# Delta-rule pipeline: Gram products moved from PSUM bank 5 to bank 2, with new PE waits and a reordered PE and DVE step

A Trainium2 kernel in raw Bass, reviewed for correctness before it was run.

## The reference

~~~python
import numpy as np
import jax
import jax.numpy as jnp
def _softmax(x, axis=-1):
    return jax.nn.softmax(x, axis=axis)
def _gelu(x):
    return jax.nn.gelu(x, approximate=True)
def _silu(x):
    return jax.nn.silu(x)
def _sigmoid(x):
    return jax.nn.sigmoid(x)
def _layernorm(x, axis=-1, eps=1e-05):
    m = jnp.mean(x, axis=axis, keepdims=True)
    v = jnp.var(x, axis=axis, keepdims=True)
    return (x - m) / jnp.sqrt(v + eps)
def _scatter_add(tgt, idx, src, axis=0):
    return tgt.at[idx].add(src)
def _segment_sum(src, seg, n):
    return jax.ops.segment_sum(src, seg, n)
kernel_name = 'mk_prb_d2_jaxref_r8_6b1a92'
def setup_inputs(seed: int=0):
    np.random.seed(seed)
    _w = jnp.asarray
    def _L0_attn_setup():
        import jax, jax.numpy as jnp
        import numpy as np
        H = 256
        HK = 16
        HV = 32
        DK = 128
        DV = 128
        KDIM = HK * DK
        VDIM = HV * DV
        CONV_DIM = 2 * KDIM + VDIM
        KSIZE = 4
        KV_RATIO = HV // HK
        EPS = 1e-06
        T = 128
        def _l2norm(x):
            return x * jax.lax.rsqrt(jnp.sum(x * x, axis=-1, keepdims=True) + 1e-06)
        key = jax.random.key(seed)
        ks = jax.random.split(key, 8)
        s = lambda k, shape, sc=0.02: jax.random.normal(k, shape, jnp.float32) * sc
        return dict(hidden_states=jax.random.normal(ks[0], (1, T, H), jnp.float32), W_qkvz=s(ks[1], (H, 2 * KDIM + 2 * VDIM)), W_ba=s(ks[2], (H, 2 * HV)), conv_w=s(ks[3], (CONV_DIM, KSIZE), 0.2), dt_bias=jax.random.normal(ks[4], (HV,), jnp.float32) * 0.1, A_log=jnp.log(jax.random.uniform(ks[5], (HV,), jnp.float32, minval=0.01, maxval=16.0)), norm_w=jnp.ones((DV,), jnp.float32), W_out=s(ks[6], (VDIM, H)))
    _L0_attn_in = _L0_attn_setup()
    def _L0_ffn_setup():
        import jax, jax.numpy as jnp
        import numpy as np
        E, R, K = (8, 8, 2)
        D, F = (256, 1024)
        B, S = (2, 256)
        SCALING = 16.0 / 8.0
        def act(x):
            return jax.nn.gelu(x, approximate=True)
        key = jax.random.key(seed)
        ks = jax.random.split(key, 12)
        return {'hidden_states': jax.random.normal(ks[0], (B, S, D), jnp.float32), 'W_r': jax.random.normal(ks[1], (E, D), jnp.float32) * 0.02, 'b_r': jnp.zeros((E,), jnp.float32), 'W1': jax.random.normal(ks[2], (F, D), jnp.float32) * 0.02, 'b1': jnp.zeros((F,), jnp.float32), 'W2': jax.random.normal(ks[3], (D, F), jnp.float32) * 0.02, 'b2': jnp.zeros((D,), jnp.float32), 'A1': jax.random.normal(ks[4], (E, R, D), jnp.float32) * 0.02, 'B1': jax.random.normal(ks[5], (F, R) * 1 + ()).reshape(1, F, R).repeat(1, 0) * 0.0 + jax.random.normal(ks[5], (E, F, R), jnp.float32) * 0.02, 'A2': jax.random.normal(ks[6], (E, R, F), jnp.float32) * 0.02, 'B2': jax.random.normal(ks[7], (E, D, R), jnp.float32) * 0.02}
    _L0_ffn_in = _L0_ffn_setup()
    def _L1_attn_setup():
        import jax, jax.numpy as jnp
        import numpy as np
        from jax import lax
        B, L, H = (2, 512, 256)
        NH = 16
        DK = H // NH
        C = 64
        EPS = 1e-05
        N_LAYER = 24
        def _gla_chunk(q, k, v, gf):
            b, Ls, dk = q.shape
            dv = v.shape[-1]
            n = Ls // C
            qc = q.reshape(b, n, C, dk).transpose(1, 0, 2, 3)
            kc = k.reshape(b, n, C, dk).transpose(1, 0, 2, 3)
            vc = v.reshape(b, n, C, dv).transpose(1, 0, 2, 3)
            gc = gf.reshape(b, n, C, dk).transpose(1, 0, 2, 3)
            Bc = jnp.cumsum(gc, axis=2)
            tril = jnp.tril(jnp.ones((C, C), bool))
            def step(S, inp):
                qh, kh, vh, Bh = inp
                Blast = Bh[:, -1, :]
                D = Bh[:, :, None, :] - Bh[:, None, :, :]
                A = jnp.einsum('bid,bjd,bijd->bij', qh, kh, jnp.exp(D))
                A = jnp.where(tril, A, 0.0)
                o_intra = jnp.einsum('bij,bjv->biv', A, vh)
                o_inter = jnp.einsum('bid,bdv->biv', qh * jnp.exp(Bh), S)
                kd = kh * jnp.exp(Blast[:, None, :] - Bh)
                S_new = S * jnp.exp(Blast)[..., None] + jnp.einsum('bjd,bjv->bdv', kd, vh)
                return (S_new, o_intra + o_inter)
            S0 = jnp.zeros((b, dk, dv), q.dtype)
            _, o = lax.scan(step, S0, (qc, kc, vc, Bc))
            return o.transpose(1, 0, 2, 3).reshape(b, Ls, dv)
        key = jax.random.key(seed)
        ks = jax.random.split(key, 7)
        std = 0.02
        return {'hidden_states': jax.random.normal(ks[0], (B, L, H), jnp.float32), 'Wq': jax.random.normal(ks[1], (DK, H), jnp.float32) * std, 'Wk': jax.random.normal(ks[2], (DK, H), jnp.float32) * std, 'Wog': jax.random.normal(ks[3], (H, H), jnp.float32) * std, 'Wig': jax.random.normal(ks[4], (H, H), jnp.float32) * std, 'Wo': jax.random.normal(ks[5], (H, H), jnp.float32) * (std / np.sqrt(2 * N_LAYER)), 'g_norm_w': jnp.ones((H,), jnp.float32)}
    _L1_attn_in = _L1_attn_setup()
    def _L1_ffn_setup():
        import jax, jax.numpy as jnp
        import numpy as np
        def _sparsify_2to4(h):
            B, S, I = h.shape
            g = h.reshape(B, S, I // 4, 4)
            a = jnp.abs(g)
            _, idx = jax.lax.top_k(a, 2)
            pos = jnp.arange(4)
            mask = (pos == idx[..., 0:1]) | (pos == idx[..., 1:2])
            return (g * mask.astype(g.dtype)).reshape(B, S, I)
        key = jax.random.key(seed)
        k1, k2, k3, k4 = jax.random.split(key, 4)
        B, S, H, I = (4, 256, 256, 1024)
        x = jax.random.normal(k1, (B, S, H), dtype=jnp.float32)
        w_gate = jax.random.normal(k2, (H, I), dtype=jnp.float32) / np.sqrt(H)
        w_up = jax.random.normal(k3, (H, I), dtype=jnp.float32) / np.sqrt(H)
        w_down = jax.random.normal(k4, (I, H), dtype=jnp.float32) / np.sqrt(I)
        return {'x': x, 'w_gate': w_gate, 'w_up': w_up, 'w_down': w_down}
    _L1_ffn_in = _L1_ffn_setup()
    _d = {'L0_attn_hidden_states': _L0_attn_in['hidden_states'], 'L0_attn_W_qkvz': _L0_attn_in['W_qkvz'], 'L0_attn_W_ba': _L0_attn_in['W_ba'], 'L0_attn_conv_w': _L0_attn_in['conv_w'], 'L0_attn_dt_bias': _L0_attn_in['dt_bias'], 'L0_attn_A_log': _L0_attn_in['A_log'], 'L0_attn_norm_w': _L0_attn_in['norm_w'], 'L0_attn_W_out': _L0_attn_in['W_out'], 'L0_ffn_W_r': _L0_ffn_in['W_r'], 'L0_ffn_b_r': _L0_ffn_in['b_r'], 'L0_ffn_W1': _L0_ffn_in['W1'], 'L0_ffn_b1': _L0_ffn_in['b1'], 'L0_ffn_W2': _L0_ffn_in['W2'], 'L0_ffn_b2': _L0_ffn_in['b2'], 'L0_ffn_A1': _L0_ffn_in['A1'], 'L0_ffn_B1': _L0_ffn_in['B1'], 'L0_ffn_A2': _L0_ffn_in['A2'], 'L0_ffn_B2': _L0_ffn_in['B2'], 'L1_attn_Wq': _L1_attn_in['Wq'], 'L1_attn_Wk': _L1_attn_in['Wk'], 'L1_attn_Wog': _L1_attn_in['Wog'], 'L1_attn_Wig': _L1_attn_in['Wig'], 'L1_attn_Wo': _L1_attn_in['Wo'], 'L1_attn_g_norm_w': _L1_attn_in['g_norm_w'], 'L1_ffn_w_gate': _L1_ffn_in['w_gate'], 'L1_ffn_w_up': _L1_ffn_in['w_up'], 'L1_ffn_w_down': _L1_ffn_in['w_down']}
    _x0 = _d['L0_attn_hidden_states']
    _d['L0_attn_hidden_states'] = jax.random.normal(jax.random.fold_in(jax.random.key(seed), 1), (2, 1024, 256), dtype=_x0.dtype)
    del _x0
    return _d
def reference(L0_attn_hidden_states, L0_attn_W_qkvz, L0_attn_W_ba, L0_attn_conv_w, L0_attn_dt_bias, L0_attn_A_log, L0_attn_norm_w, L0_attn_W_out, L0_ffn_W_r, L0_ffn_b_r, L0_ffn_W1, L0_ffn_b1, L0_ffn_W2, L0_ffn_b2, L0_ffn_A1, L0_ffn_B1, L0_ffn_A2, L0_ffn_B2, L1_attn_Wq, L1_attn_Wk, L1_attn_Wog, L1_attn_Wig, L1_attn_Wo, L1_attn_g_norm_w, L1_ffn_w_gate, L1_ffn_w_up, L1_ffn_w_down):
    def _L0_attn_ref(hidden_states, W_qkvz, W_ba, conv_w, dt_bias, A_log, norm_w, W_out):
        import jax, jax.numpy as jnp
        import numpy as np
        H = 256
        HK = 16
        HV = 32
        DK = 128
        DV = 128
        KDIM = HK * DK
        VDIM = HV * DV
        CONV_DIM = 2 * KDIM + VDIM
        KSIZE = 4
        KV_RATIO = HV // HK
        EPS = 1e-06
        T = 128
        def _l2norm(x):
            return x * jax.lax.rsqrt(jnp.sum(x * x, axis=-1, keepdims=True) + 1e-06)
        B, Tn, _ = hidden_states.shape
        qkvz = hidden_states @ W_qkvz
        ba = hidden_states @ W_ba
        qkvz = qkvz.reshape(B, Tn, HK, 2 * DK + 2 * KV_RATIO * DV)
        q = qkvz[..., :DK]
        k = qkvz[..., DK:2 * DK]
        v = qkvz[..., 2 * DK:2 * DK + KV_RATIO * DV].reshape(B, Tn, HV, DV)
        z = qkvz[..., 2 * DK + KV_RATIO * DV:].reshape(B, Tn, HV, DV)
        ba = ba.reshape(B, Tn, HK, 2 * KV_RATIO)
        b = ba[..., :KV_RATIO].reshape(B, Tn, HV)
        a = ba[..., KV_RATIO:].reshape(B, Tn, HV)
        mixed = jnp.concatenate([q.reshape(B, Tn, KDIM), k.reshape(B, Tn, KDIM), v.reshape(B, Tn, VDIM)], axis=-1)
        x = mixed.transpose(0, 2, 1)
        x = jnp.pad(x, ((0, 0), (0, 0), (KSIZE - 1, 0)))
        y = jax.lax.conv_general_dilated(x, conv_w[:, None, :], (1,), 'VALID', feature_group_count=CONV_DIM)
        y = jax.nn.silu(y).transpose(0, 2, 1)
        q = y[..., :KDIM].reshape(B, Tn, HK, DK)
        k = y[..., KDIM:2 * KDIM].reshape(B, Tn, HK, DK)
        v = y[..., 2 * KDIM:].reshape(B, Tn, HV, DV)
        beta = jax.nn.sigmoid(b)
        g = -jnp.exp(A_log) * jax.nn.softplus(a + dt_bias)
        q = jnp.repeat(_l2norm(q), KV_RATIO, axis=2) * DK ** (-0.5)
        k = jnp.repeat(_l2norm(k), KV_RATIO, axis=2)
        def scan_one(qs, ks, vs, gs, bs):
            def step(S, inp):
                qt, kt, vt, gt, bt = inp
                S = S * jnp.exp(gt)[:, None, None]
                kv = jnp.einsum('hk,hkv->hv', kt, S)
                delta = (vt - kv) * bt[:, None]
                S = S + kt[:, :, None] * delta[:, None, :]
                o = jnp.einsum('hk,hkv->hv', qt, S)
                return (S, o)
            S0 = jnp.zeros((HV, DK, DV), qs.dtype)
            _, out = jax.lax.scan(step, S0, (qs, ks, vs, gs, bs))
            return out
        core = jax.vmap(scan_one)(q, k, v, g, beta)
        gated = core * jax.nn.silu(z)
        gated = gated * jax.lax.rsqrt(jnp.mean(gated * gated, axis=-1, keepdims=True) + EPS)
        gated = gated * norm_w
        return gated.reshape(B, Tn, VDIM) @ W_out
    def _L0_ffn_ref(hidden_states, W_r, b_r, W1, b1, W2, b2, A1, B1, A2, B2):
        import jax, jax.numpy as jnp
        import numpy as np
        E, R, K = (8, 8, 2)
        D, F = (256, 1024)
        B, S = (2, 256)
        SCALING = 16.0 / 8.0
        def act(x):
            return jax.nn.gelu(x, approximate=True)
        b, s, d = hidden_states.shape
        N = b * s
        x = hidden_states.reshape(N, d)
        probs = jax.nn.softmax(x @ W_r.T + b_r, axis=-1)
        w_topk, idx_topk = jax.lax.top_k(probs, K)
        base1 = x @ W1.T + b1
        u1 = jnp.einsum('nd,erd->ner', x, A1)
        B1_rf = B1.transpose(0, 2, 1).reshape(E * R, F)
        B2_rf = B2.transpose(0, 2, 1).reshape(E * R, d)
        res = jnp.zeros((N, d), hidden_states.dtype)
        for k in range(K):
            oh = jax.nn.one_hot(idx_topk[:, k], E, dtype=x.dtype)
            z1 = (u1 * oh[:, :, None]).reshape(N, E * R)
            h = act(base1 + z1 @ B1_rf * SCALING)
            u2 = jnp.einsum('nf,erf->ner', h, A2)
            z2 = (u2 * oh[:, :, None]).reshape(N, E * R)
            y = h @ W2.T + b2 + z2 @ B2_rf * SCALING
            res = res + w_topk[:, k:k + 1] * y
        return res.reshape(b, s, d)
    def _L1_attn_ref(hidden_states, Wq, Wk, Wog, Wig, Wo, g_norm_w):
        import jax, jax.numpy as jnp
        import numpy as np
        from jax import lax
        B, L, H = (2, 512, 256)
        NH = 16
        DK = H // NH
        C = 64
        EPS = 1e-05
        N_LAYER = 24
        def _gla_chunk(q, k, v, gf):
            b, Ls, dk = q.shape
            dv = v.shape[-1]
            n = Ls // C
            qc = q.reshape(b, n, C, dk).transpose(1, 0, 2, 3)
            kc = k.reshape(b, n, C, dk).transpose(1, 0, 2, 3)
            vc = v.reshape(b, n, C, dv).transpose(1, 0, 2, 3)
            gc = gf.reshape(b, n, C, dk).transpose(1, 0, 2, 3)
            Bc = jnp.cumsum(gc, axis=2)
            tril = jnp.tril(jnp.ones((C, C), bool))
            def step(S, inp):
                qh, kh, vh, Bh = inp
                Blast = Bh[:, -1, :]
                D = Bh[:, :, None, :] - Bh[:, None, :, :]
                A = jnp.einsum('bid,bjd,bijd->bij', qh, kh, jnp.exp(D))
                A = jnp.where(tril, A, 0.0)
                o_intra = jnp.einsum('bij,bjv->biv', A, vh)
                o_inter = jnp.einsum('bid,bdv->biv', qh * jnp.exp(Bh), S)
                kd = kh * jnp.exp(Blast[:, None, :] - Bh)
                S_new = S * jnp.exp(Blast)[..., None] + jnp.einsum('bjd,bjv->bdv', kd, vh)
                return (S_new, o_intra + o_inter)
            S0 = jnp.zeros((b, dk, dv), q.dtype)
            _, o = lax.scan(step, S0, (qc, kc, vc, Bc))
            return o.transpose(1, 0, 2, 3).reshape(b, Ls, dv)
        x = hidden_states
        q = jax.nn.softmax(x @ Wq.T, axis=-1)
        k = jax.nn.sigmoid(x @ Wk.T)
        v = x
        gf = jax.nn.log_sigmoid(-k)
        o = _gla_chunk(q, k, v, gf)
        go = o @ Wog.T + x @ Wig.T
        on = o * lax.rsqrt(jnp.mean(o * o, axis=-1, keepdims=True) + EPS) * g_norm_w
        o = on * (go * jax.nn.sigmoid(go))
        return o @ Wo.T
    def _L1_ffn_ref(x, w_gate, w_up, w_down):
        import jax, jax.numpy as jnp
        import numpy as np
        def _sparsify_2to4(h):
            B, S, I = h.shape
            g = h.reshape(B, S, I // 4, 4)
            a = jnp.abs(g)
            _, idx = jax.lax.top_k(a, 2)
            pos = jnp.arange(4)
            mask = (pos == idx[..., 0:1]) | (pos == idx[..., 1:2])
            return (g * mask.astype(g.dtype)).reshape(B, S, I)
        h = jax.nn.silu(jnp.einsum('bsh,hi->bsi', x, w_gate)) * jnp.einsum('bsh,hi->bsi', x, w_up)
        h_sparse = _sparsify_2to4(h)
        return jnp.einsum('bsi,ih->bsh', h_sparse, w_down)
    x = L0_attn_hidden_states
    xn = _layernorm(x, axis=-1)
    x = x + _L0_attn_ref(xn, L0_attn_W_qkvz, L0_attn_W_ba, L0_attn_conv_w, L0_attn_dt_bias, L0_attn_A_log, L0_attn_norm_w, L0_attn_W_out) + _L0_ffn_ref(xn, L0_ffn_W_r, L0_ffn_b_r, L0_ffn_W1, L0_ffn_b1, L0_ffn_W2, L0_ffn_b2, L0_ffn_A1, L0_ffn_B1, L0_ffn_A2, L0_ffn_B2)
    xn = _layernorm(x, axis=-1)
    x = x + _L1_attn_ref(xn, L1_attn_Wq, L1_attn_Wk, L1_attn_Wog, L1_attn_Wig, L1_attn_Wo, L1_attn_g_norm_w) + _L1_ffn_ref(xn, L1_ffn_w_gate, L1_ffn_w_up, L1_ffn_w_down)
    return x
_drawn_inputs = setup_inputs
def setup_inputs(seed=0):
    import zlib
    import numpy as np
    out = dict(_drawn_inputs(seed))
    spreads = {'L0_attn_norm_w': (1.0, 0.6),
     'L0_ffn_b_r': (0.0, 0.779),
     'L0_ffn_b1': (0.0, 0.338),
     'L0_ffn_b2': (0.0, 0.1),
     'L1_attn_g_norm_w': (1.0, 0.6)}
    factors = {'L0_attn_W_ba': 3.242,
     'L0_attn_dt_bias': 44.82,
     'L0_ffn_W_r': 3.919,
     'L0_ffn_A1': 6.279,
     'L0_ffn_B1': 6.393,
     'L0_ffn_A2': 6.285,
     'L0_ffn_B2': 6.378,
     'L1_attn_Wq': 8.0,
     'L1_attn_Wk': 8.0,
     'L1_attn_Wog': 8.0,
     'L1_attn_Wig': 8.0,
     'L1_attn_Wo': 7.055}
    for name, (base, spread) in spreads.items():
        noise = np.random.default_rng([zlib.crc32(name.encode()), seed]).standard_normal(out[name].shape)
        drawn = base * np.exp(spread * noise) if base else spread * noise
        out[name] = jnp.asarray(drawn.astype(out[name].dtype))
    for name, factor in factors.items():
        out[name] = (out[name] * factor).astype(out[name].dtype)
    return out
~~~

## The kernel before

This version passed the check below.

Parts that the change does not touch are left out, as marked.

~~~python
from contextlib import ExitStack, contextmanager
import concourse.bass as bass
from concourse import mybir
F32 = mybir.dt.float32
U32 = mybir.dt.uint32
ALU = mybir.AluOpType
ACT = mybir.ActivationFunctionType
AX = mybir.AxisListType
P = 128
B, T, D = 2, 1024, 256
KT = D // P
C = T // P
NT = B * C
HK, HV, DK = 16, 32, 128
U = 4
STEPS = HK * C
PAIRS = STEPS // 2
SLOTS = 16
NKIND = 7
CUM, BETA, NGAM, GAM, DEC, GLAST0, GLAST1 = range(NKIND)
H = P // 2
MAT = H * (H + 1)
LN_EPS = 1e-5
# ... lines 24 to 48 left out
def phase_semaphores(nc):
    held = []
    def new(name):
        held.append(nc.alloc_semaphore(name))
# ... lines 53 to 56 left out
def masks(nc, ctx):
    sb = lambda n, s, d=F32: ctx.enter_context(nc.sbuf_tensor(n, s, d))
# ... lines 59 to 66 left out
    made = ctx.enter_context(nc.semaphore("masks_made"))
    rows_made = ctx.enter_context(nc.semaphore("rows_made"))
# ... lines 69 to 88 left out
def delta_rule(nc, ins, m, l2, hd, acc, xn, xnT, gates, rows):
    S_P, S_S, S_F, S_L, S_D, S_E = 0, 1, 2, 6, 7, 8
    RING = 8
    with ExitStack() as ctx:
        sb = lambda n, sh, d=F32: ctx.enter_context(nc.sbuf_tensor(n, sh, d))
# ... lines 94 to 108 left out
        ET = sb("ET", [P, U, H])
# ... lines 110 to 112 left out
        N = [sb(f"N{r}", [P, U, H]) for r in range(RING)]
# ... lines 114 to 117 left out
        Wp = [sb(f"Wp{r}", [P, 2, U, 64]) for r in range(2)]
        Wf = [sb(f"Wf{r}", [P, U, H]) for r in range(2)]
        Bk = sb("Bk", [64, 16, 16])
        Tb = sb("Tb", [64, 16, 16])
        Wb = sb("Wb", [64, 16, 16])
        btmp = sb("btmp", [64, 64])
        mkX = sb("mkX", [P, P])
        mkP = sb("mkP", [P, 64])
        Xs = sb("Xs", [P, U, 64])
        Wk = [sb(f"Wk{r}", [P, U, 64]) for r in range(2)]
        S = sb("S", [P, U, P])
        R = sb("R", [P, U, P])
        Us = sb("Us", [P, U, P])
        oq = [sb(f"oq{r}", [P, U, P]) for r in range(2)]
        zz = [sb(f"zz{r}", [P, B, 256]) for r in range(2)]
        gat = sb("gat", [P, U, P])
        gatn = sb("gatn", [P, U, P])
        gT = sb("gT", [P, U, P])
        junk = sb("sq_kq", [P, U, P], mybir.dt.bfloat16)
        junkg = sb("sq_gat", [P, U, P], mybir.dt.bfloat16)
        bank = [ctx.enter_context(nc.psum_tensor(f"bank{i}", [P, 512], F32)) for i in range(8)]
        bU = [b[:].rearrange("p (u n) -> p u n", u=U) for b in bank]
        bB = [b[:].rearrange("p (b n) -> p b n", b=B) for b in bank]
        pX, pW = (bank[4][:, 256 * h:256 * h + 256].rearrange("p (u n) -> p u n", u=U) for h in range(2))
        pGram = bank[5][:, 0:256].rearrange("p (s j n) -> p s j n", s=2, j=2)
        pKS, pU = (bank[6][:, 256 * h:256 * h + 256].rearrange("p (v n) -> p v n", v=2) for h in range(2))
        pQS = bank[7][:, 256:512].rearrange("p (v n) -> p v n", v=2)
        pKU = [bank[6 + b][:, 0:256].rearrange("p (v n) -> p v n", v=2) for b in range(B)]
        pAU = bU[3]
        half = (slice(0, H), slice(H, P))
        nd = nc.dram_tensor("blk_n", (4 * U * MAT,), F32, kind="Internal").ap()
        td = nc.dram_tensor("blk_t", (4 * U * MAT,), F32, kind="Internal").ap()
        wd = nc.dram_tensor("blk_w", (4 * U * MAT,), F32, kind="Internal").ap()
        def part_of(d, h):
            return bass.AP(tensor=d.tensor, offset=h * 2 * U * MAT, ap=[[2 * U * MAT // P, P], [1, 2 * U * MAT // P]])
        def matrices(d, first, n, b):
            return bass.AP(tensor=d.tensor, offset=(2 * first + b) * MAT, ap=[[H, H], [2 * MAT, n], [1, H]])
        def blocks(d):
            return bass.AP(tensor=d.tensor, offset=0, ap=[[16 * (H + 1), 64], [H, 16], [1, 16]])
        (setup, wz_in, wo_in, nw_in, tz_in, n_out, blk_in, t_out, t_in, w_out, w_in) = (ev(n) for n in (
            "setup", "wz_in", "wo_in", "nw_in", "tz_in", "n_out", "blk_in", "t_out", "t_in", "w_out",
            "w_in"))
        (pa_mm, pb_mm, z_mm, kq_tp, v_tp, gram_mm, ks_mm, qs_mm, u_mm, up_mm, au_mm, g_tp, out_mm) = (
            ev(n) for n in ("pa_mm", "pb_mm", "z_mm", "kq_tp", "v_tp", "gram_mm", "ks_mm", "qs_mm", "u_mm",
                            "up_mm", "au_mm", "g_tp", "out_mm"))
        (x16_mm, w1_mm, w2_mm, w3_mm) = (ev(n) for n in ("x16_mm", "w1_mm", "w2_mm", "w3_mm"))
        (xs_rdy, w1_rdy, w2_rdy, w3_rdy) = (ev(n) for n in ("xs_rdy", "w1_rdy", "w2_rdy", "w3_rdy"))
        (tanh_rdy, zt_rdy, oq_rdy, ssq_rdy, exp_rdy, kd_rdy, vb_rdy, ssg_rdy, araw_rdy, braw_rdy, gT_rdy, gatn_rdy) = (
            ev(n) for n in ("tanh_rdy", "zt_rdy", "oq_rdy", "ssq_rdy", "exp_rdy", "kd_rdy", "vb_rdy", "ssg_rdy",
                            "araw_rdy", "braw_rdy", "gT_rdy", "gatn_rdy"))
        (acc_rdy, R_rdy, zz_rdy, y_rdy, Us_rdy, N_rdy, S_rdy, o_rdy, gat_rdy, attn_rdy) = (ev(n) for n in (
            "acc_rdy", "R_rdy", "zz_rdy", "y_rdy", "Us_rdy", "N_rdy", "S_rdy", "o_rdy", "gat_rdy", "attn_rdy"))
        tap_a = {k: ev(f"tap{k}a_rdy") for k in (2, 1, 0)}
        tap_b = {k: ev(f"tap{k}b_rdy") for k in (2, 1, 0)}
        (gs_rdy, ET_rdy, halo_rdy, sse_rdy, nrm_rdy, nn_rdy, der_rdy, o1_rdy, o2_rdy, o3_rdy, sc_rdy) = (
            ev(n) for n in ("gs_rdy", "ET_rdy", "halo_rdy", "sse_rdy", "nrm_rdy", "nn_rdy", "der_rdy",
# ... lines 174 to 183 left out
        ROWS = 14
# ... lines 185 to 192 left out
        def ends(eng, s, sem, t, back=0):
            if s.i is None:
                wait(eng, sem, min(t.done(back), STEPS))
        def upto(s, val):
            return min(val, STEPS) if s.i is None else val
        def held(eng, val):
# ... lines 199 to 204 left out
        def last_chunk(s, back):
            return s.off(back) - (STEPS - C) if s.i is None and s.off(back) >= STEPS - C else None
        def quarter(t, h):
            return 2 * (t.c % 2) + h
        def kq_of(t):
            return ykq[t.c // 2]
        with nc.Block() as block:
            @block.sync
            def _(sp):
# ... lines 214 to 250 left out
                def decays(s):
                    t = s.back(S_F - 2)
                    if not t.live:
                        return
# ... lines 255 to 258 left out
                    for b in range(B):
                        sp.dma_start(rowb[t.c % 2][half[b]].rearrange("p (s v) n -> p s (v n)", s=2),
                                     rows[t.c, b, :, bass.ds(t.head(), 1), :].rearrange("s h n -> s (h n)").partition_broadcast(H)
                                     ).then_inc(rowb_in[t.c % 2], 16)
# ... lines 263 to 272 left out
                def base_out(s):
                    t = s.back(S_F + 3)
                    if not t.live or t.c % 2:
                        return
# ... lines 277 to 291 left out
                    for b in range(B):
                        sp.dma_start(Tp[r][half[b]].rearrange("p c u n -> p (c u) n"),
                                     matrices(td, 0, 2 * U, b)).then_inc(t_in, 16)
                    sp.wait_ge(m["made"], 2)
                    wait(sp, w_out, sent)
                    wait(sp, w3_rdy, solved)
                    for b in range(B):
                        sp.dma_start(Wp[r][half[b]].rearrange("p c u n -> p (c u) n"),
                                     matrices(wd, 0, 2 * U, b)).then_inc(w_in, 16)
                def dump(s):
                    t = s.back(S_F)
                    if not t.live:
                        return
# ... lines 305 to 308 left out
                    for b in range(B):
                        sp.dma_start(matrices(nd, U * (t.c % 2), U, b), N[t.c % RING][half[b]]).then_inc(n_out, 16)
                def base_load(s):
                    t = s.back(S_F + 1)
                    if not t.live or t.c % 2 == 0:
                        return
# ... lines 315 to 332 left out
            def _(pool):
# ... lines 334 to 337 left out
                for u in range(U):
                    last = pool.tensor_copy(le4[half[0], u, :], m["le"][half[0], half[0]])
                last.then_inc(le4_rdy, 1)
                pool.wait_ge(le4_rdy, 1)
                for u in range(U):
                    last = pool.tensor_copy(le4[half[1], u, :], m["le"][half[1], half[1]])
                last.then_inc(setup, 1)
                pool.wait_ge(setup, 2)
# ... lines 346 to 356 left out
                def step_gates(s):
                    t = s.back(S_F - 1)
                    if not t.live:
                        return
# ... lines 361 to 364 left out
                def derive(s):
                    t = s.back(S_F)
                    if not t.live:
                        return
                    y = ty[t.c]
                    made, free = held(pool, t.done()), held(pool, t.done(8))
                    pool.wait_ge(m["made"], 2)
                    pool.wait_ge(ssq_rdy, made)
                    wait(pool, gatn_rdy, free)
                    pool.tensor_scalar(y[:, SSE, :], y[:, SSQ, :], 4e-6, None, ALU.add).then_inc(sse_rdy, 1)
# ... lines 375 to 380 left out
                    pool.tensor_tensor(y[:, CC, :].rearrange("p (b v) -> p b v", b=B),
                                       gs[t.c][:, BETA, :].rearrange("p (b v) -> p b v", b=B),
                                       y[:, NN, 0:2].unsqueeze(2).broadcast_to([P, B, 2]), ALU.mult).then_inc(der_rdy, 1)
                def causal(s):
                    t = s.back(S_F)
                    if not t.live:
                        return
                    pool.wait_ge(exp_rdy, t.done())
                    wait(pool, attn_rdy, t.done(1))
                    pool.tensor_tensor(ETm[:], ET[:], le4[:], ALU.mult).then_inc(ET_rdy, 1)
                def scaled(s):
                    t = s.back(S_F)
                    if not t.live:
                        return
# ... lines 395 to 412 left out
                def out_scale(s):
                    t = s.back(S_E)
                    if not t.live:
                        return
# ... lines 417 to 450 left out
                def base_first(s):
                    t = s.back(S_F + 1)
                    if not t.live or t.c % 2 == 0:
                        return
# ... lines 455 to 457 left out
                def base_middle(s):
                    t = s.back(S_F + 1)
                    if not t.live or t.c % 2 == 0:
                        return
                    for j in range(3, 11):
                        base_row(t, j)
                def base_rest(s):
                    t = s.back(S_F + 3)
                    if not t.live or t.c % 2:
                        return
                    for j in range(11, 13):
                        base_row(t, j)
                def base_last(s):
                    t = s.back(S_F + 3)
                    if not t.live or t.c % 2:
                        return
# ... lines 474 to 478 left out
                def norm_scale(s):
                    c = last_chunk(s, S_E + 1)
                    if c is None or c >= C:
                        return
# ... lines 483 to 487 left out
                def body(s):
# ... lines 489 to 491 left out
                    scaled(s)
                    causal(s)
                    base_rest(s)
                    base_first(s)
# ... lines 496 to 501 left out
            def _(pe):
                pe.wait_ge(setup, 4)
                def keys(s, h):
# ... lines 505 to 508 left out
                    for b in range(B):
                        i = pe.matmul(bank[6][half[b], 0:256], kq_of(t)[:, 0, quarter(t, h), b, :],
                                      S[:, 2 * b:2 * b + 2, :].rearrange("p v n -> p (v n)"), start=True, stop=True)
                    i.then_inc(ks_mm, 1)
                def queries(s, h):
# ... lines 514 to 517 left out
                    for b in range(B):
                        i = pe.matmul(bank[7][half[b], 256:512], kq_of(t)[:, 1, quarter(t, h), b, :],
                                      S[:, 2 * b:2 * b + 2, :].rearrange("p v n -> p (v n)"), start=True, stop=True)
                    i.then_inc(qs_mm, 1)
                def x16(s):
# ... lines 523 to 530 left out
                    for u in range(U):
                        for h in half:
                            i = pe.matmul(pX[h, u], Nt[h, u, :], T[h, u, :], start=True, stop=True)
                    i.then_inc(x16_mm, 1)
                def w1(s):
# ... lines 536 to 538 left out
                    W = Wp[t.c // 2 % 2][:, t.c % 2]
# ... lines 540 to 543 left out
                    for u in range(U):
                        for h in half:
                            i = pe.matmul(pW[h, u], Xs[h, u, :], W[h, u, :], start=True, stop=True)
                    i.then_inc(w1_mm, 1)
                def w2(s):
# ... lines 549 to 554 left out
                    for u in range(U):
                        for h in half:
                            i = pe.matmul(pX[h, u], Xs[h, u, :], Wk[0][h, u, :], start=True, stop=True)
                    i.then_inc(w2_mm, 1)
                def w3(s):
# ... lines 560 to 563 left out
                    pe.wait_ge(m["made"], 2)
                    wait(pe, w2_rdy, done)
                    for u in range(U):
                        for h in half:
                            i = pe.matmul(pW[h, u], Xs[h, u, :], Wk[1][h, u, :], start=True, stop=True)
                    i.then_inc(w3_mm, 1)
                def front_tp(s):
                    t = s.back(S_F - 1)
                    if not t.live:
                        return
                    y = kq_of(t)
                    wait(pe, y_rdy, t.pairs(2, 1))
                    wait(pe, kd_rdy, t.done(1))
                    wait(pe, gT_rdy, t.done(S_E + 1 - S_F))
                    for j in range(2):
                        for h in range(2):
                            i = pe.transpose(bU[2][:, 2 * j + h], y[:, j, quarter(t, h)].rearrange("p b n -> p (b n)"), m["ident"][:])
                    i.then_inc(kq_tp, 1)
                def causal(s):
                    t = s.back(S_F)
                    if not t.live:
                        return
                    y = kq_of(t)
                    wait(pe, attn_rdy, t.done(1))
                    for h in range(2):
                        for b in range(B):
                            i = pe.matmul(bank[5][half[b], P * h:P * h + P], y[:, 0, quarter(t, h), b, :], y[:, :, quarter(t, h), b, :],
                                          start=True, stop=True)
                    i.then_inc(gram_mm, 1)
                def values(s):
                    t = s.back(S_F)
                    if not t.live:
                        return
                    wait(pe, y_rdy, t.pairs(2, 2))
                    wait(pe, braw_rdy, upto(s, t.done(-S_F)))
                    ends(pe, s, acc_rdy, t, S_E + 1 - S_F)
                    for h in range(2):
                        for v in range(2):
                            i = pe.transpose(bU[0][:, 2 * h + v], yv[:, v, quarter(t, h)].rearrange("p b n -> p (b n)"), m["ident"][:])
                    i.then_inc(v_tp, 1)
                def project(s, j):
                    t = s.back(S_P)
                    if not t.live:
                        return
                    w = wv if t.c % 2 else wkq
                    if t.c % 2:
                        pe.wait_ge(wv_in, t.head(32, 32))
                    else:
                        pe.wait_ge(wkq_in, t.head(64, 64))
                    if j:
                        wait(pe, acc_rdy, t.done(S_E + 1))
                        ends(pe, s, vb_rdy, t, S_F + 1)
                        ends(pe, s, braw_rdy, t, 1)
                    else:
                        wait(pe, zz_rdy, upto(s, t.done(S_L + 1)))
                        ends(pe, s, araw_rdy, t, 1)
                    q = t.c // 2
# ... lines 621 to 625 left out
                def zproj(s, h):
# ... lines 627 to 629 left out
                    if h == 0:
                        pe.wait_ge(wz_in, t.head(16, 16))
                        wait(pe, araw_rdy, upto(s, t.done(-S_L)))
                        ends(pe, s, zz_rdy, t, 1)
                    n = 2 * t.c + h
# ... lines 635 to 639 left out
                def solve(s, h):
# ... lines 641 to 647 left out
                    for v in range(2):
                        for b in half:
                            i = pe.matmul(pU[b, v], Wf[t.c % 2][b, 2 * h + v, :], R[b, 2 * h + v, :], start=True, stop=True)
                    i.then_inc(u_mm, 1)
                def increment(s, h):
# ... lines 653 to 657 left out
                    for v in range(2):
                        for b in range(B):
                            i = pe.matmul(pKU[b][:, v], kd[t.c % RING][half[b], 2 * h + v, :], Us[half[b], 2 * h + v, :],
                                          start=True, stop=True)
                    i.then_inc(up_mm, 1)
                def attend(s, h):
                    t = s.back(S_D + h)
                    if not t.live:
                        return
                    solved, made, read = held(pe, t.part(h)), held(pe, t.done()), held(pe, t.done(1))
                    pe.wait_ge(m["made"], 2)
                    wait(pe, Us_rdy, solved)
                    wait(pe, attn_rdy, made)
                    wait(pe, o_rdy, read)
                    for v in range(2):
                        for b in half:
                            u = 2 * h + v
                            i = pe.matmul(pAU[b, u], attn[t.c % RING][b, u, :], Us[b, u, :], start=True, stop=True)
                    i.then_inc(au_mm, 1)
                def gated_tp(s):
                    t = s.back(S_E)
                    if not t.live:
                        return
                    pe.wait_ge(gatn_rdy, t.done())
                    wait(pe, kd_rdy, upto(s, t.done(S_F - S_E)))
                    c = last_chunk(s, S_E + 4)
                    if c is not None:
                        pe.wait_ge(ln_out, c + 1)
                    for u in range(U):
                        i = pe.transpose(bU[2][:, u], gatn[:, u, :], m["ident"][:])
                    i.then_inc(g_tp, 1)
                def project_out(s):
                    t = s.back(S_E)
                    if not t.live:
                        return
                    pe.wait_ge(gT_rdy, t.done())
                    wait(pe, wo_in, t.head(16, 16))
                    wait(pe, vb_rdy, upto(s, t.done(S_F - S_E)))
                    ends(pe, s, acc_rdy, t, 1)
                    for h in range(2):
                        for v in range(2):
                            i = pe.matmul(bB[0][:, h], gT[:, 2 * h + v, :], wout[:, v, :], start=(v == 0), stop=(v == 1))
                    i.then_inc(out_mm, 1)
                def norm_tp(s):
                    c = last_chunk(s, S_E + 3)
                    if c is None or c >= C:
                        return
                    pe.wait_ge(ln_xn, c + 1)
                    pe.wait_ge(kd_rdy, STEPS)
                    pe.wait_ge(gT_rdy, min(STEPS - C + c + 4, STEPS))
                    if c:
                        pe.wait_ge(ln_out, c)
                    for k in range(KT):
                        for h in range(2):
                            i = pe.transpose(bU[2][:, 2 * k + h], xn[:, 2 * c + h, k * P:(k + 1) * P], m["ident"][:])
                    i.then_inc(ln_tp, 1)
                def low_rank(s):
                    c = last_chunk(s, S_E + 4)
                    if c is None or c >= C:
                        return
                    pe.wait_ge(ln_out, c + 1)
                    pe.wait_ge(attn_rdy, STEPS)
                    if c:
                        pe.wait_ge(qk_out, c)
                    for h in range(2):
                        n = 2 * c + h
                        for k in range(KT):
                            i = pe.matmul(bank[5][:, 32 * h:32 * h + 32], xnT[:, k, n * P:(n + 1) * P], l2["wqkT"][:, k, :],
                                          start=(k == 0), stop=(k == KT - 1))
                    i.then_inc(qk_mm, 1)
                def body(s):
                    keys(s, 0)
                    queries(s, 0)
                    causal(s)
                    x16(s)
                    solve(s, 0)
                    attend(s, 1)
                    w1(s)
                    increment(s, 0)
                    project(s, 0)
                    project(s, 1)
                    keys(s, 1)
                    queries(s, 1)
                    w2(s)
                    solve(s, 1)
                    attend(s, 0)
                    w3(s)
                    increment(s, 1)
                    values(s)
                    gated_tp(s)
                    zproj(s, 0)
                    zproj(s, 1)
                    low_rank(s)
                    front_tp(s)
                    project_out(s)
                    norm_tp(s)
                pipeline(pe, body)
            @block.scalar
            def _(act):
                act.wait_ge(setup, 4)
                act.wait_ge(nw_in, 16)
                def silu(s):
                    t = s.back(S_S)
                    if not t.live:
                        return
                    wait(act, tap_a[0], t.done())
                    wait(act, tap_b[0], t.done())
                    if t.c % 2:
# ... lines 766 to 789 left out
                def norms(s):
                    t = s.back(S_F)
                    if not t.live:
                        return
                    act.wait_ge(kq_tp, t.done())
                    for q in range(4):
                        i = act.activation(junk[:, q, :], bU[2][:, q], ACT.Square, accum_out=ty[t.c][:, SSQ, q:q + 1])
                    i.then_inc(ssq_rdy, 1)
                def clamp(s):
                    t = s.back(S_F - 1)
                    if not t.live:
                        return
# ... lines 802 to 807 left out
                def expo(s):
                    t = s.back(S_F - 1)
                    if not t.live:
                        return
# ... lines 812 to 815 left out
                def kdec(s):
                    t = s.back(S_F)
                    if not t.live:
                        return
                    act.wait_ge(gs_rdy, t.done())
                    wait(act, up_mm, t.part(1, 2 * RING))
                    for u in range(U):
                        i = act.activation(kd[t.c % RING][:, u, :], bU[2][:, u // 2], ACT.Copy, scale=gs[t.c][:, DEC, u:u + 1])
                    i.then_inc(kd_rdy, 1)
                def vscale(s):
                    t = s.back(S_F)
                    if not t.live:
                        return
# ... lines 829 to 835 left out
                def squares(s):
                    t = s.back(S_E)
                    if not t.live:
                        return
# ... lines 840 to 856 left out
                def gtev(s):
                    t = s.back(S_E)
                    if not t.live:
                        return
# ... lines 861 to 863 left out
                def normed(s):
                    t = s.back(S_E)
                    if not t.live:
                        return
# ... lines 868 to 871 left out
                def norm_ev(s):
                    c = last_chunk(s, S_E + 3)
                    if c is None or c >= C:
                        return
# ... lines 876 to 878 left out
                def low_rank_ev(s):
                    c = last_chunk(s, S_E + 4)
                    if c is None or c >= C:
                        return
# ... lines 883 to 904 left out
            def _(dve):
# ... lines 906 to 910 left out
                def accumulate(s):
                    t = s.back(S_E + 1)
                    if not t.live:
                        return
# ... lines 915 to 917 left out
                def norm_stats(s):
                    c = last_chunk(s, S_E + 1)
                    if c is None or c >= C:
                        return
# ... lines 922 to 929 left out
                def norm_apply(s):
                    c = last_chunk(s, S_E + 2)
                    if c is None or c >= C:
                        return
# ... lines 934 to 1003 left out
                def strict(s):
                    t = s.back(S_F)
                    if not t.live:
                        return
# ... lines 1008 to 1012 left out
                    dve.tensor_tensor(split(N[t.c % RING][:]), split(ETn[:]),
                                      pGram[:, :, 0, :].unsqueeze(2).broadcast_to([P, 2, 2, H]), ALU.mult).then_inc(N_rdy, 1)
                def attention(s):
                    t = s.back(S_F)
                    if not t.live:
                        return
# ... lines 1019 to 1022 left out
                    dve.tensor_tensor(split(attn[t.c % RING][:]), split(ETm[:]),
                                      pGram[:, :, 1, :].unsqueeze(2).broadcast_to([P, 2, 2, H]), ALU.mult).then_inc(attn_rdy, 1)
                def update(s, h):
                    t = s.back(S_D)
# ... lines 1027 to 1035 left out
                def output(s):
# ... lines 1037 to 1045 left out
                    dve.tensor_tensor(gat[:].rearrange("p u n -> p (u n)"), gat[:].rearrange("p u n -> p (u n)"),
                                      zz[t.c % 2][:].rearrange("p b n -> p (b n)"), ALU.mult).then_inc(gat_rdy, 1)
                def tap(s, j, ks):
                    t = s.back(S_P)
                    if not t.live:
                        return
                    h = t.c % 2
                    cw, done, raw_rdy = (cv if h else ckq), (tap_a, tap_b)[j], (araw_rdy, braw_rdy)[j]
                    dve.wait_ge(raw_rdy, t.done())
                    for k in ks:
                        if k < 2:
                            dve.wait_ge(done[k + 1], t.done())
                        y = conv[h][:, j].rearrange("p c b n -> p (c b) n")
                        dve.scalar_tensor_tensor(out=y, in0=raw[h][:, j, :, :, k:k + H].rearrange("p c b n -> p (c b) n"),
                                                 scalar=cw[:, j, k:k + 1], in1=y, op0=ALU.mult,
                                                 op1=ALU.add).then_inc(done[k], 1)
                def body(s):
                    rhs(s, 0)
                    accumulate(s)
                    xev16(s)
                    uscale(s, 0)
                    gate(s)
                    add_w1(s)
                    output(s)
                    update(s, 0)
                    silu(s)
                    strict(s)
                    rhs(s, 1)
                    attention(s)
                    add_w2(s)
                    uscale(s, 1)
                    tap(s, 0, (2,))
                    add_w3(s)
                    update(s, 1)
                    tap(s, 0, (1, 0))
                    tap(s, 1, (2, 1, 0))
                    norm_apply(s)
                    norm_stats(s)
                pipeline(dve, body)
E8, RK, FFN = 8, 8, 1024
ER, FT = E8 * RK, FFN // P
GA = ER + E8
def routed_tiles(nc, ctx):
    sb = lambda n, sh, d=F32: ctx.enter_context(nc.sbuf_tensor(n, sh, d))
    return {
        "w1T": sb("w1T", [P, KT, FFN]), "w2A": sb("w2A", [P, FT, D + ER]), "b1c": sb("b1c", [P, FT]),
        "b2r": sb("b2r", [P, D]), "b1a": sb("b1a", [P, FFN]), "b1d": sb("b1d", [P, FFN]), "b2m": sb("b2m", [P, D]),
        "topw": sb("f_topw", [P, NT]), "wsum": sb("f_ws", [P, NT]), "sel": sb("f_sel", [P, NT, 2, E8]),
        "z1T": sb("f_z1T", [P, NT * P]), "rb": sb("f_rb", [P, NT * P]),
        "wba": sb("wba", [P, KT, 4 * HK]), "dtb": sb("dtb", [P, HV]), "alog": sb("alog", [P, HV]),
    }
def front(nc, ins, m, l2, r, hd, x, xn, xnT):
    w1T, w2A, b1c, b2r, b1a, b1d, b2m, topw, wsum, sel, z1T, rb = (r[k] for k in (
        "w1T", "w2A", "b1c", "b2r", "b1a", "b1d", "b2m", "topw", "wsum", "sel", "z1T", "rb"))
    OUT = ("Wog", "Wig", "Wo")
    with ExitStack() as ctx:
        tmp = lambda n, sh, d=F32: ctx.enter_context(nc.sbuf_tensor(n, sh, d))
# ... lines 1103 to 1122 left out
        rstd = tmp("ln_rstd", [P, NT])
        half = tmp("ln_half", [P, NT])
        lg = tmp("f_lg", [P, NT, E8])
        mx = tmp("f_mx", [P, NT])
# ... lines 1127 to 1134 left out
        tp = [ctx.enter_context(nc.psum_tensor(f"tp{i}", [P, 512], F32)) for i in range(4)]
        psA = ctx.enter_context(nc.psum_tensor("psA", [P, 3, 512], F32))
# ... lines 1137 to 1144 left out
        NQ = NT // 4
        with nc.Block() as block:
# ... lines 1147 to 1179 left out
            def _(pool):
                sb_, leb, gtb, midb = sameb, l2["leb"], l2["gtb"], l2["midb"]
                pool.iota(ii[:], pattern=[[1, E8]], base=0, channel_multiplier=0)
                pool.memset(half[:], -0.5).then_inc(pool_rdy, 1)
                pool.wait_ge(pool_rdy, 1)
                pool.tensor_copy(iota[:], ii[:])
# ... lines 1186 to 1199 left out
                pool.wait_ge(ve_rdy, 1)
                pool.tensor_tensor(rstd[:], rstd[:], half[:], ALU.pow).then_inc(rstd_rdy, 1)
                pool.tensor_tensor(leb[:], sb_[:], m["le"][:], ALU.mult)
                pool.tensor_tensor(gtb[:], sb_[:], m["gt"][:], ALU.mult)
# ... lines 1204 to 1412 left out
def routed_loop(nc, ins, m, l2, r, hd, x, xn, xnT, gates, rows):
    w1T, w2A, b1c, b2r, b1a, b1d, b2m, topw, wsum, sel, z1T, rb, wba, dtb, alog = (r[k] for k in (
        "w1T", "w2A", "b1c", "b2r", "b1a", "b1d", "b2m", "topw", "wsum", "sel", "z1T", "rb", "wba", "dtb", "alog"))
    with ExitStack() as ctx:
        sb = lambda n, sh, d=F32: ctx.enter_context(nc.sbuf_tensor(n, sh, d))
# ... lines 1418 to 1432 left out
        NS = NT // 4
# ... lines 1434 to 1438 left out
        psH = ctx.enter_context(nc.psum_tensor("psH", [P, 3, 512], F32))
        psB = ctx.enter_context(nc.psum_tensor("psB", [P, 2, 512], F32))
        psY = ctx.enter_context(nc.psum_tensor("psY", [P, 2, 512], F32))
        psZ = ctx.enter_context(nc.psum_tensor("psZ", [P, 512], F32))
# ... lines 1443 to 1666 left out
def second_layer(nc, ins, m, l2, x, xn, xnT, out):
    DQ, H2 = 16, 64
    F, FT = 1024, 8
    with ExitStack() as ctx:
        sb = lambda n, sh, d=F32: ctx.enter_context(nc.sbuf_tensor(n, sh, d))
# ... lines 1672 to 1678 left out
        GL = sb("GL", [2 * DQ, NT])
        with ExitStack() as c2:
            tmp = lambda n, sh: c2.enter_context(nc.sbuf_tensor(n, sh, F32))
# ... lines 1682 to 1688 left out
            psc = c2.enter_context(nc.psum_tensor("psc", [P, 3, 512], F32))
            psg = c2.enter_context(nc.psum_tensor("psg", [P, 512], F32))
            pe_s, act_s, dve_s, pk_zero = (c2.enter_context(nc.semaphore("ag_" + n)) for n in ("pe", "act", "dve", "zero"))
# ... lines 1692 to 1759 left out
        S = sb("a_S", [2 * DQ, D])
# ... lines 1761 to 1782 left out
        bG = [ctx.enter_context(nc.psum_tensor(f"t_G{i}", [P, 512], F32)) for i in range(2)]
        bU, bH, bY, bT, bA, bO = (ctx.enter_context(nc.psum_tensor("t_" + i, [P, 512], F32)) for i in (
# ... lines 1785 to 1795 left out
        OUT_AT = 4
# ... lines 1797 to 1801 left out
        with nc.Block() as block:
# ... lines 1803 to 1917 left out
            def _(s):
# ... lines 1919 to 1948 left out
                def size(n, i):
                    s.wait_ge(h_rdy[i], n + 1)
                    wait(s, c_rdy, n)
                    half = slice(i * 512, (i + 1) * 512)
                    s.activation(a[:, half], h[n % 2][:, half], ACT.Abs).then_inc(a_rdy, 1)
                def hidden_ev(n, i):
                    s.wait_ge(h_tp[i], n + 1)
# ... lines 1956 to 1977 left out
            def _(v):
# ... lines 1979 to 2001 left out
                def hidden(n, i):
# ... lines 2003 to 2010 left out
                    v.tensor_tensor(h[n % 2][:, i * 512:(i + 1) * 512], hg[:, i, :], bU[:], ALU.mult).then_inc(h_rdy[i], 1)
                def causal(n):
                    v.wait_ge(a_mm, n + 1)
                    wait(v, o_mm, n)
# ... lines 2015 to 2042 left out
                for n in range(NT + 2):
# ... lines 2044 to 2049 left out
                    if live(n):
                        causal(n)
                        hidden(n, 1)
                        state(n)
                        mean(n)
                        sparsify(n)
def build(nc, ins, out):
    with ExitStack() as ctx:
        sb = lambda n, sh, d=F32: ctx.enter_context(nc.sbuf_tensor(n, sh, d))
# ... lines 2059 to 2071 left out
        with ExitStack() as c2:
            gates = c2.enter_context(nc.sbuf_tensor("gates", [P, STEPS, NKIND, U], F32))
            rows = nc.dram_tensor("decay_rows", (C, B, 2, HK, P), F32, kind="Internal").ap()
            hd = {k: c2.enter_context(nc.sbuf_tensor(k, sh, F32)) for k, sh in (
                ("wkq", [P, KT, 256]), ("wv", [P, KT, 256]), ("ckq", [P, 2, 4]), ("cv", [P, 2, 4]))}
            hd["wkq_in"], hd["wv_in"] = nc.alloc_semaphore("wkq_in"), nc.alloc_semaphore("wv_in")
            hd["rows_out"] = nc.alloc_semaphore("rows_out")
# ... lines 2079 to 2084 left out
_INS = [
# ... lines 2086 to 2113 left out
_OUT = (B, T, D)
def kernel(**inputs):
# ... lines 2116 to 2121 left out
    for name in _INS:
        a = _np.ascontiguousarray(inputs[name])
        arrays[f"in_{name}_dram"] = a
        ins[name] = nc.dram_tensor(f"in_{name}_dram", a.shape, _mybir.dt.from_np(a.dtype), kind="ExternalInput").ap()
    out = nc.dram_tensor("out_0_dram", _OUT, F32, kind="ExternalOutput").ap()
# ... lines 2127 to 2130 left out
~~~

## The change

The Gram matmul of each step now writes the first half of PSUM bank 2, which already carries the key/query transposes, the gated-output transposes and the final norm transposes, so bank 5 is free during the main loop. `causal` on PE moves behind the second `keys`/`queries` pair and waits until ScalarE has read the key/query transposes (`kd_rdy`, `ssq_rdy`). `gated_tp`, the next user of the bank in the step, waits for `attn_rdy`. On DVE, `strict` and `attention` move later and `tap(s, 0, (2,))` moves earlier, so DVE has other work while the Gram product is made.

~~~diff
--- before.py
+++ after.py
@@ -138,9 +138,9 @@
         bank = [ctx.enter_context(nc.psum_tensor(f"bank{i}", [P, 512], F32)) for i in range(8)]
         bU = [b[:].rearrange("p (u n) -> p u n", u=U) for b in bank]
         bB = [b[:].rearrange("p (b n) -> p b n", b=B) for b in bank]
         pX, pW = (bank[4][:, 256 * h:256 * h + 256].rearrange("p (u n) -> p u n", u=U) for h in range(2))
-        pGram = bank[5][:, 0:256].rearrange("p (s j n) -> p s j n", s=2, j=2)
+        pGram = bank[2][:, 0:256].rearrange("p (s j n) -> p s j n", s=2, j=2)
         pKS, pU = (bank[6][:, 256 * h:256 * h + 256].rearrange("p (v n) -> p v n", v=2) for h in range(2))
         pQS = bank[7][:, 256:512].rearrange("p (v n) -> p v n", v=2)
         pKU = [bank[6 + b][:, 0:256].rearrange("p (v n) -> p v n", v=2) for b in range(B)]
         pAU = bU[3]
@@ -584,11 +584,13 @@
                     if not t.live:
                         return
                     y = kq_of(t)
                     wait(pe, attn_rdy, t.done(1))
+                    pe.wait_ge(kd_rdy, t.done())
+                    pe.wait_ge(ssq_rdy, t.done())
                     for h in range(2):
                         for b in range(B):
-                            i = pe.matmul(bank[5][half[b], P * h:P * h + P], y[:, 0, quarter(t, h), b, :], y[:, :, quarter(t, h), b, :],
+                            i = pe.matmul(bank[2][half[b], P * h:P * h + P], y[:, 0, quarter(t, h), b, :], y[:, :, quarter(t, h), b, :],
                                           start=True, stop=True)
                     i.then_inc(gram_mm, 1)
                 def values(s):
                     t = s.back(S_F)
@@ -679,8 +681,9 @@
                     if not t.live:
                         return
                     pe.wait_ge(gatn_rdy, t.done())
                     wait(pe, kd_rdy, upto(s, t.done(S_F - S_E)))
+                    wait(pe, attn_rdy, upto(s, t.done(S_F - S_E)))
                     c = last_chunk(s, S_E + 4)
                     if c is not None:
                         pe.wait_ge(ln_out, c + 1)
                     for u in range(U):
@@ -727,9 +730,8 @@
                     i.then_inc(qk_mm, 1)
                 def body(s):
                     keys(s, 0)
                     queries(s, 0)
-                    causal(s)
                     x16(s)
                     solve(s, 0)
                     attend(s, 1)
                     w1(s)
@@ -737,8 +739,9 @@
                     project(s, 0)
                     project(s, 1)
                     keys(s, 1)
                     queries(s, 1)
+                    causal(s)
                     w2(s)
                     solve(s, 1)
                     attend(s, 0)
                     w3(s)
@@ -1068,14 +1071,14 @@
                     add_w1(s)
                     output(s)
                     update(s, 0)
                     silu(s)
+                    tap(s, 0, (2,))
+                    rhs(s, 1)
                     strict(s)
-                    rhs(s, 1)
-                    attention(s)
                     add_w2(s)
                     uscale(s, 1)
-                    tap(s, 0, (2,))
+                    attention(s)
                     add_w3(s)
                     update(s, 1)
                     tap(s, 0, (1, 0))
                     tap(s, 1, (2, 1, 0))
~~~

## The check

The check is the build for the chip, then a run in the instruction-level simulator with its race detector on. The run must end, and the outputs must be finite and agree with the reference within bounds. The ways it can end:

A. it passes
B. a data race: two accesses to the same memory (SBUF, PSUM or DRAM) that nothing orders, a PSUM bank conflict among them
C. a semaphore race: a wait that different increments can meet, or an increment or clear that is not ordered with a wait and can change what the wait sees
D. deadlock or hang: instructions wait on each other for ever, whether the build finds the cycle, the simulator stops, or the run times out
E. NaN or inf turns up in an output or on the way
F. wrong values: finite, but they differ from the reference by more than the check allows
G. a read of memory that was never written or still holds another tile's data, or an access out of bounds
H. the build refuses the kernel: no space, an operand or instruction that the hardware rules do not allow, or a check of the builder such as low-precision accumulation
I. the chip stops the program with an error

## The review, before the run

Bank 2 carries the risk, since it now has four PE writers. Let i be the item whose Gram product is made in trip s = i+2 (`S_F` = 2). PE order on bank 2 in that trip is `causal` (item i), `gated_tp` (item i-6, `S_E` = 8), `front_tp` (item i+1, stage `S_F - 1`), and late in the run `norm_tp`.

**front_tp(i) to causal(i).** The transposes are read by `norms` and `kdec` on ScalarE. `causal` waits `kd_rdy` and `ssq_rdy` at `t.done()` = i+1. Closed.

**causal(i) to gated_tp(i-6).** `strict` and `attention` on DVE read `pGram`. The new `wait(pe, attn_rdy, upto(s, t.done(S_F - S_E)))` evaluates to i+1. In DVE order `attention` follows `strict`, so one semaphore covers both. In the tail the value is clipped to STEPS, which is right. Closed.

**gated_tp(i-6) to front_tp(i+1).** `wait(pe, gT_rdy, t.done(S_E + 1 - S_F))` is done(7) of item i+1, or i-5, the count after gated item i-6. Closed in steady state.

**causal(i) to front_tp(i+1) while the pipeline fills.** `gated_tp` returns at `if not t.live` until s = 8, and the new `attn_rdy` wait sits behind that return. `front_tp` is live from s = 1 and has no `attn_rdy` wait. It has `y_rdy`, `kd_rdy` at `t.done(1)`, and `gT_rdy`, whose value is zero or less for items 1 to 6.

Trip s = 2 in full:
- PE runs `project`, then `causal` (item 0), which writes bank 2 columns 0:256.
- `keys`, `solve`, `attend`, `increment`, `gated_tp` and `zproj` belong to stages 6 and later and are idle. The block-solve products also belong to later stages.
- `values` (item 0) waits `y_rdy` and `braw_rdy`. `y_rdy` comes from DVE `silu`, which precedes `strict` and `attention` in the DVE body. `braw_rdy` comes from ScalarE's evacuation of `project`.
- `front_tp` (item 1) needs `kd_rdy` >= 1, which `causal` already required, and `y_rdy` from the pair's key/query `silu`. It then writes all four 128-column blocks of bank 2.
- DVE may still be in `tap(s, 0, (2,))`, `strict` (item 0) or `attention` (item 0). The last two read bank 2 columns 0:256.

No visible wait leads from `attention` (item 0) to `front_tp` (item 1). The first PE wait for it is `wait(pe, attn_rdy, t.done(1))` in `causal` (item 1), one trip later. The same gap repeats for `front_tp` items 1 to 6, trips 2 to 7. Moving `attention` behind `add_w2` and `uscale` widens the window in trips 6 and 7, where these become live.

In the old version `pGram` was in bank 5, and the wait in `causal` was enough. Now PE writes the bytes DVE reads, in the same bank and quadrants. The Trainium skill's PSUM page says a TensorE write against a VectorE read in one bank and quadrant is a collision, not arbitrated.

**Tail.** `norm_tp` starts at s = STEPS+3. The `gated_tp` calls from STEPS+1 on have already waited for `attn_rdy` = STEPS. Safe. `low_rank` on bank 5 keeps its `attn_rdy` STEPS wait.

**Deadlock.**
- `strict` needs `gram_mm`, and `causal` precedes `w2` on PE, so `add_w2` after `strict` is consistent.
- `uscale(s, 1)` needs `solve(s, 1)`, which needs `rhs(s, 1)`, now before `strict`. Fine.
- `attention` comes before `add_w3`, and `gated_tp` comes after `w3`. Fine.
- `tap(s, 0, (2,))` needs `araw_rdy` from ScalarE's evacuation of `project(s, 0)`, which precedes `causal`.
- The ScalarE body order is not shown. A cycle would need `kdec` or `norms` to sit behind something that needs what PE makes after `causal`, such as `vscale`. This is a small doubt.

**Shapes and numerics.** The output slice `bank[2][half[b], P * h:P * h + P]` matches the new `pGram` view. `start=True, stop=True` everywhere means no accumulation is shared in the bank. The reordered taps keep their 2, 1, 0 chain through `done[k + 1]`.

Least trust: `front_tp` in trips 2 to 7, against `strict` and `attention` of the preceding item.

Chances: A 6, B 80, C 1, D 6, E 1, F 4, G 1, H 1, I 0.
Forecast: B.

## The result

The version failed with a data race.

~~~text
PsumBankConflict: PSUM bank conflict (core 0): PE WRITE(bank2) and the earlier DVE READ(bank2) both use PSUM bank 2, partitions 0-31, and nothing orders them: the earlier instruction is DVE instruction #310 and engine PE is only synchronized with DVE instructions through #307. Two engines may not access one 2048-byte PSUM bank within the same 32-partition quadrant at the same time, reads included and whether or not their bytes overlap (here partitions 0-127 on DVE and 0-127 on PE): the bank is one single-ported RAM per partition and the hardware does not arbitrate. On trn2 the NEFF runs to completion and NRT reports TRAINIUM_NC_ERROR_TYPE_PSUM_COLLISION (NRT_EXEC_COMPLETED_WITH_ERR, code 1004), a colliding read can return corrupted data and a colliding Activation or DVE write is mostly dropped; measured for every pairing of a PE write, an Activation read or write and a DVE read or write in one block, clean across quadrants and across banks. Order the two with a semaphore wait, or put them on different banks. (neuron-cc's scheduler fences such pairs, in a pass concourse does not run; Tile serializes the accesses to each PSUM bank.)
Prior Instruction I-12969 : DVE TensorTensor wait:S[gram_mm]>=1 out=[dt.float32@attn0_set:[[256, 128], [1, 256]]] in=[dt.float32@ETm_set:[[256, 128], [1, 256]], dt.float32@bank2_set+64:[[512, 128], [128, 2], [0, 2], [1, 64]]] op=AluOpType.mult  update:S[attn_rdy]++1
Current Instruction I-5738 :  PE Matmult wait:S[kd_rdy]>=1 out=[dt.float32@bank2_set:[[512, 128], [1, 128]]] in=[dt.float32@ident_set:[[128, 128], [1, 128]], dt.float32@ykq0_set+256:[[1024, 128], [1, 128]]] start_tensor_calc=True stop_tensor_calc=True is_transpose=True tile_size=(128, 128) tile_position=(0, 0) 
~~~

## The repair

A later version passed the same check. Against the failing version:

~~~diff
--- before.py
+++ after.py
@@ -568,18 +568,19 @@
                             i = pe.matmul(pW[h, u], Xs[h, u, :], Wk[1][h, u, :], start=True, stop=True)
                     i.then_inc(w3_mm, 1)
                 def front_tp(s):
                     t = s.back(S_F - 1)
                     if not t.live:
                         return
                     y = kq_of(t)
                     wait(pe, y_rdy, t.pairs(2, 1))
                     wait(pe, kd_rdy, t.done(1))
+                    wait(pe, attn_rdy, t.done(1))
                     wait(pe, gT_rdy, t.done(S_E + 1 - S_F))
                     for j in range(2):
                         for h in range(2):
                             i = pe.transpose(bU[2][:, 2 * j + h], y[:, j, quarter(t, h)].rearrange("p b n -> p (b n)"), m["ident"][:])
                     i.then_inc(kq_tp, 1)
                 def causal(s):
                     t = s.back(S_F)
                     if not t.live:
                         return
~~~

## Why

The cause is a missing wait in `front_tp`, which the bank move made necessary. `pGram` became `bank[2][:, 0:256]`, and `front_tp` already wrote all four 128-column blocks of `bU[2]`. The waits added to `causal` protect ScalarE's reads of the transposes from the Gram product, and the wait added to `gated_tp` protects the new Gram readers from the gated transposes. `front_tp`, which also overwrites what the Gram readers read, got no wait.

The tool's pair can be counted out. The prior instruction is a DVE multiply of `ETm` into `attn0` that waits `gram_mm` >= 1, so it is `attention` for item 0. `S_F` is 2, so it belongs to trip 2. The current instruction is a PE transpose into the first 128 columns of bank 2, reading `ykq0_set+256` and waiting `kd_rdy` >= 1. In `front_tp` that wait is `wait(pe, kd_rdy, t.done(1))`, and the value 1 fits item 1, whose `quarter` is 2 for h = 0. `front_tp` works on stage `S_F - 1`, so this is also trip 2.

In PE order, trip 2 runs `causal` (item 0), then `values` (item 0), then `front_tp` (item 1). The waits of `front_tp` come to this:
- `y_rdy` concerns the inputs of the transposes.
- `kd_rdy` >= 1 says that `kdec` on ScalarE has read item 0's key transposes.
- `gT_rdy` has the value 1 + 1 - 7, which is negative and orders nothing.

None of these follows from `attention` (item 0). The message agrees: the read is DVE instruction #310, and PE is synchronized only through #307. In the new DVE body, `tap(s, 0, (2,))`, `strict` and `attention` are the live steps after `silu`, up to `attention`, in that trip. Three instructions past #307 fit that order, but several bodies are left out, so the match of number to step is an inference.

In later trips `gated_tp` closes the gap by transitivity. It precedes `front_tp` on PE and now waits `attn_rdy`. It returns at `if not t.live` until trip 8, because `S_E` is 8. In trip 8 it waits for `attn_rdy` of 7, which is item 6, before `front_tp` writes item 7. The code as printed therefore leaves `front_tp` items 1 to 6, trips 2 to 7, exposed. The tool showed only the first; the others are read from the code.

Before the change the Gram product lay in bank 5, which `front_tp` never touches. `wait(pe, attn_rdy, t.done(1))` in `causal` was then enough during the main loop.

The repair is one line, `wait(pe, attn_rdy, t.done(1))`, in `front_tp`. For item i it asks for i increments, so `attention` of item i-1 has completed before the bank is overwritten. `strict` is earlier in DVE order and reads the same view, so the one semaphore covers both. This is a real ordering and cures the fault. It closes no cycle: as far as the bodies are printed, the DVE steps before `attention` depend on PE work that stands before `front_tp`, and the later version passed. No other line changed, so the bank move and both reorderings were kept.

From trip 8 on, the new wait repeats what `gated_tp` enforces. The evidence does not settle what it costs in time, nor whether the DVE reorder mattered. By the code, the old DVE order with the new bank lacks the same wait (not run).

## On a chip

Yes, it can do harm on a chip, depending on timing: the Trainium skill's PSUM page says a TensorE write and a VectorE read of one bank and quadrant are not arbitrated, that the run ends with status 1004, and that colliding reads mostly return wrong data. The bytes overlap as well, since the transpose writes columns 0 to 127 and `attention` reads from column 64, so a transpose that finished first would hand `attention` key data in place of Gram products. That second harm rests on the code and was not run.

## The review in hindsight

The review forecast B and named the pair the tool reported, down to the items: `front_tp` (item 1) against `attention` (item 0) in trip 2.

The deciding step was to close bank 2 in steady state and then repeat the check for the trips in which `gated_tp` is not live. Its sentence "`gated_tp` returns at `if not t.live` until s = 8, and the new `attn_rdy` wait sits behind that return", with the next one, that `front_tp` "is live from s = 1 and has no `attn_rdy` wait", states the fault. Evaluating `gT_rdy` as "zero or less for items 1 to 6" removed another candidate.

Some statements went beyond the print, such as that `braw_rdy` comes from ScalarE and that `y_rdy` comes from DVE `silu`, whose body is left out. The tool's #307 fits the latter.

## What to carry to other kernels

When a buffer moves into a PSUM bank that already has tenants, list every writer of that bank in engine order with the readers of each, and check for a wait between every two accesses from different engines that can meet, reads against reads included. A wait that reaches a writer only through an earlier stage protects nothing in trips where that stage returns early, so evaluate the waits in the filling trips with real numbers as well as in steady state. A wait whose value is zero or negative orders nothing. PSUM ordering goes by bank and quadrant, so a wait that was sufficient in a private bank has to be rechecked in a shared one.
